# A change to a kernel

A Trainium2 kernel in Tile. Each change is traced through the code before it is run; then its result is given, and at the end why.

## The inputs

From the reference program:

~~~python
kernel_name = 'mk_gps_d1_gnn_r16_3d0857'
~~~

The reference program's inputs, by name, type and shape:

~~~text
x: float32 [3125, 256]
src: int32 [100000]
dst: int32 [100000]
edge_attr_3: float32 [100000, 3]
L0_gnn_W1: float32 [256, 259]
L0_gnn_b1: float32 [256]
L0_gnn_W2: float32 [256, 512]
L0_mix_Wq: float32 [4, 256, 256]
L0_mix_Wk: float32 [4, 256, 256]
L0_mix_Wv: float32 [4, 256, 256]
L0_mix_Wo: float32 [4, 256, 256]
L0_mix_bo: float32 [4, 256]
L0_mix_ln1_g: float32 [4, 256]
L0_mix_ln1_b: float32 [4, 256]
L0_mix_W1: float32 [4, 256, 1024]
L0_mix_b1: float32 [4, 1024]
L0_mix_W2: float32 [4, 1024, 256]
L0_mix_b2: float32 [4, 256]
L0_mix_ln2_g: float32 [4, 256]
L0_mix_ln2_b: float32 [4, 256]
L0_ffn_gate_w: float32 [256, 16]
L0_ffn_gate_b: float32 [16]
L0_ffn_w1: float32 [16, 256, 512]
L0_ffn_b1: float32 [16, 512]
L0_ffn_w2: float32 [16, 512, 256]
L0_ffn_b2: float32 [16, 256]
L0_ffn_gamma: float32 [256]
L0_ffn_beta: float32 [256]
~~~

## The kernel

This version passes the check below. Parts that the changes do not touch are left out, as marked.

~~~python
from contextlib import ExitStack
import concourse.bass as bass
import concourse.tile as tile
from concourse import mybir
from concourse.masks import make_identity
from concourse._compat import with_exitstack
F32 = mybir.dt.float32
I32 = mybir.dt.int32
AF = mybir.ActivationFunctionType
ALU = mybir.AluOpType
AX = mybir.AxisListType
PSUM = bass.MemoryType.PSUM
DRAM = bass.MemoryType.DRAM
N = 3125
D = 256
P = 128
TP = 125
NT = N // TP
KC = D // P
NE = 100000
NCH = (NE + P - 1) // P
G = 8
NG = (NCH + G - 1) // G
NCP = NG * G
S = 4
SC = G // S
W = P // S
NS = NG * S
ROWS = 26 * P
DEPTH = 4
HEADS = 8
DH = D // HEADS
FF = 1024
NF = FF // P
BLOCKS = [range(0, 4), range(4, 8), range(8, 12), range(12, 16), range(16, 20), range(20, 23),
          range(23, NT)]
BT = 4
E = 16
K = 2
EF = 512
NEF = EF // P
ST = 2 * P
CAPT = (N + ST - 1) // ST
CAP = (CAPT + 1) * ST
NST = (K * N + E * (ST - 1)) // ST
GB = 5
EW = KC * EF + NEF * D + NEF + D
EPS = 1e-5
def rows_bcast(ap, parts):
    return bass.AP(tensor=ap.tensor, offset=ap.offset, ap=[[0, parts], [1, ap.shape[-1]]])
def groups(n, size):
    return [range(i, min(i + size, n)) for i in range(0, n, size)]
@with_exitstack
def gps_layer(ctx: ExitStack, tc: tile.TileContext, a, out):
    nc = tc.nc
    def cols(t0, n=1):
        return slice(t0 * TP, (t0 + n) * TP)
    consts = ctx.enter_context(tc.tile_pool(name="consts", bufs=1))
    ident = consts.tile([P, P], F32, name="ident")
    make_identity(nc, ident)
    xm = consts.tile([TP, NT, D], F32, name="xm")
    mv = consts.tile([TP, NT, 2], F32, name="mv")
    rstd = consts.tile([TP, NT], F32, name="rstd")
    def stats(pool, src, t):
        st = pool.tile([TP, 6], F32, tag="bnst", name="bnst", bufs=3)
        nc.vector.bn_stats(st, src)
        nc.vector.bn_aggr(mv[:, t, :], st)
    rs_v = consts.tile([TP, NT], F32, name="rs_v")
    rs_u = consts.tile([TP, NT], F32, name="rs_u")
    def rsqrt(dst, v, u):
        nc.vector.tensor_scalar(u.bitcast(I32), v.bitcast(I32), 1, None, op0=ALU.logical_shift_right)
        nc.vector.tensor_scalar(dst.bitcast(I32), u.bitcast(I32), -1.0, float(0x5f3759df),
                                op0=ALU.mult, op1=ALU.add)
        for _ in range(3):
            nc.vector.scalar_tensor_tensor(u, v, -0.5, dst, op0=ALU.mult, op1=ALU.mult)
            nc.vector.tensor_mul(u, u, dst)
            nc.vector.scalar_tensor_tensor(dst, u, 1.5, dst, op0=ALU.add, op1=ALU.mult)
    def finish_stats(r):
        rs = slice(r[0], r[-1] + 1)
        nc.vector.tensor_scalar(rs_v[:, rs], mv[:, rs, 1], EPS, None, op0=ALU.add)
        rsqrt(rstd[:, rs], rs_v[:, rs], rs_u[:, rs])
    def normalize(dst, src, t):
        nc.vector.tensor_scalar(dst, src, mv[:, t, 0:1], rstd[:, t:t + 1],
                                op0=ALU.subtract, op1=ALU.mult)
    with ExitStack() as ph:
        big = ph.enter_context(tc.tile_pool(name="big", bufs=1))
        wts = ph.enter_context(tc.tile_pool(name="wts", bufs=1))
        tmp = ph.enter_context(tc.tile_pool(name="tmp", bufs=1))
        edge = ph.enter_context(tc.tile_pool(name="edge", bufs=2))
        dram = ph.enter_context(tc.tile_pool(name="dram", bufs=1, space=DRAM))
        psum = ph.enter_context(tc.tile_pool(name="psum", bufs=5, space=PSUM))
        ps_w = ph.enter_context(tc.tile_pool(name="ps_w", bufs=1, space=PSUM))
        ps_s = ph.enter_context(tc.tile_pool(name="ps_s", bufs=1, space=PSUM))
        def mm_tile(name):
            return psum.tile([P, 512], F32, tag="mm", name=name)
        def transposed(src, n, name):
            ps = mm_tile(name).rearrange("p (c m) -> p c m", c=KC)
            for c in range(KC):
                for i in range(n):
                    nc.tensor.transpose(ps[:, c, i * TP:(i + 1) * TP], src[:, i, c * P:(c + 1) * P],
                                        ident[:TP, :TP])
            return ps[:, :, :n * TP]
        qT = big.tile([P, KC, N], F32, name="qT")
        hNT = big.tile([P, KC, N + W], F32, name="hNT")
        lnp = consts.tile([P, DEPTH, 4, KC], F32, name="lnp")
        ffb = consts.tile([P, DEPTH, NF], F32, name="ffb")
        onesr = consts.tile([1, P], F32, name="onesr")
        nc.vector.memset(onesr, 1.0)
        bmask = consts.tile([P, P], F32, name="bmask")
# ... lines 110 to 112 left out
        xh1s = [big.tile([TP, BT, D + 1], F32, name=f"xh1_{i}") for i in range(2)]
        for xh1 in xh1s:
            nc.vector.memset(xh1[:, :, D:], 1.0)
        msum = big.tile([P, KC, D + 1], F32, name="msum")
        kmax = [big.tile([P, KC], F32, name=f"kmax{i}") for i in range(2)]
        src_i = edge.tile([P, NCP], I32, name="src_i", bufs=1)
        dst_i = edge.tile([P, NCP], I32, tag="gat", name="dst_i", bufs=4)
        drel = edge.tile([P, NCP], F32, name="drel", bufs=1)
        slot = edge.tile([P, W], F32, name="slot", bufs=1)
        base_i = edge.tile([1, NS], I32, name="base_i", bufs=1)
        far_i = edge.tile([1, 1], I32, name="far_i", bufs=1)
        w1h = wts.tile([P, KC, D], F32, tag="wo", name="w1h")
        w1w = edge.tile([64, D], F32, name="w1w", bufs=1)
        b1 = tmp.tile([TP, D], F32, tag="b2", name="b1")
        proj = dram.tile([N, D], F32, name="proj")
        xnT_d = dram.tile([P, KC, N], F32, name="xnT_d")
        nc.gpsimd.memset(hNT, 0.0)
        xv = a["x"].rearrange("(t p) d -> p t d", p=TP)
        for r in BLOCKS:
            nc.sync.dma_start(xm[:, r[0]:r[-1] + 1, :], xv[:, r[0]:r[-1] + 1, :])
        nc.sync.dma_start(w1h, a["gnn_W1h"].rearrange("(c p) n -> p c n", p=P))
        for b in range(2):
            nc.sync.dma_start(w1w[b * 32:b * 32 + 3, :], a["gnn_W1w"])
        nc.sync.dma_start(b1, rows_bcast(a["gnn_b1"], TP))
        nc.sync.dma_start(src_i, a["src_c"])
        nc.sync.dma_start(dst_i, a["dst_c"])
        nc.sync.dma_start(lnp, a["mix_ln"])
        nc.sync.dma_start(ffb, a["mix_b1"])
        wt = {}
        def load(l, *names):
            for k in names:
                rows, n = a["mix_" + k].shape[1:]
                wt[k] = wts.tile([P, rows // P, n], F32, tag=k.lower(), name="w" + k.lower())
                nc.sync.dma_start(wt[k], a["mix_" + k][l].rearrange("(c p) n -> p c n", p=P))
        load(0, "Wk", "Wq", "Wv")
        nc.gpsimd.iota(slot, pattern=[[1, W]], base=0, channel_multiplier=0,
                       allow_small_or_imprecise_dtypes=True)
        nc.vector.tensor_copy(drel, dst_i)
        strips = drel.rearrange("p (g j) -> p g j", j=SC)
        least = edge.tile([P, NS], F32, name="least", bufs=1)
        nc.vector.tensor_reduce(least, strips, axis=AX.X, op=ALU.min)
        lcol = edge.tile([P, 1], F32, name="lcol", bufs=1)
        for s0 in range(0, NS, NG):
            part = least[:, s0:s0 + NG]
            ps = mm_tile("least_ps")[:NG, :P]
            nc.tensor.transpose(ps, part, ident)
            nc.vector.tensor_reduce(lcol[:NG], ps, axis=AX.X, op=ALU.min)
            ps = mm_tile("base_ps")[:, :NG]
            nc.tensor.transpose(ps, lcol[:NG].to_broadcast([NG, P]), ident[:NG, :NG])
            nc.vector.tensor_copy(part, ps)
        nc.vector.tensor_copy(base_i, least[:1, :])
        nc.vector.tensor_tensor(strips, strips, least[:, :, None].to_broadcast([P, NS, SC]),
                                op=ALU.subtract)
        for p0, p1 in ((NE % P, 2 * (NE % P)), (2 * (NE % P), P)):
            nc.vector.memset(drel[p0:p1, NCH - 1:NCH], -1.0)
        nc.vector.memset(drel[:, NCH:], -1.0)
        most = edge.tile([P, 1], F32, name="most", bufs=1)
        nc.vector.tensor_reduce(most, drel, axis=AX.X, op=ALU.max)
        ps = mm_tile("most_ps")[:1, :P]
        nc.tensor.transpose(ps, most, ident)
        nc.vector.tensor_reduce(most[:1], ps, axis=AX.X, op=ALU.max)
        nc.vector.tensor_scalar(far_i, most[:1], float(W), None, op0=ALU.is_ge)
        for r in BLOCKS:
# ... lines 176 to 180 left out
            xnT = tmp.tile([P, KC, BT * TP], F32, tag="hT", name="xnT", bufs=2)
            for q in groups(len(r), 2):
                t0, n, o = r[q[0]], len(q), q[0] * TP
                ps = transposed(xm[:, t0:t0 + n, :], n, "xnT_ps")
                nc.scalar.copy(xnT[:, :, o:o + n * TP], ps)
            nc.sync.dma_start(xnT_d[:, :, cols(r[0], len(r))], xnT[:, :, :len(r) * TP])
            for q in groups(len(r), 2):
                t0, n, o = r[q[0]], len(q), q[0]
                pp = mm_tile("proj_ps")[:TP].rearrange("p (i d) -> p i d", d=D)
                for i in range(n):
                    for c in range(KC):
                        nc.tensor.matmul(pp[:, i, :], xnT[:, c, cols(o + i)], w1h[:, c, :],
                                         start=(c == 0), stop=(c == KC - 1))
                pj = tmp.tile([TP, 2, D], F32, tag="pj", name="pj", bufs=2)
                nc.vector.tensor_add(pj[:, :n, :], pp[:, :n, :],
                                     b1[:, None, :].to_broadcast([TP, n, D]))
                nc.sync.dma_start(proj[t0 * TP:(t0 + n) * TP, :].rearrange("(i p) d -> p i d", p=TP),
                                  pj[:, :n, :])
        def load_half(q):
            gat = edge.tile([P, G // 2, D], F32, name="gat", bufs=4)
            ea = edge.tile([64, SC * P], F32, name="ea")
            for b in range(2):
                e0 = (2 * q + b) * SC * P
                nc.sync.dma_start(ea[b * 32:b * 32 + 3, :], a["eaT"][:, e0:e0 + SC * P])
            for j in range(G // 2):
                c = q * (G // 2) + j
                nc.gpsimd.indirect_dma_start(
                    out=gat[:, j, :], out_offset=None, in_=proj,
                    in_offset=bass.IndirectOffsetOnAxis(ap=src_i[:, c:c + 1], axis=0))
            return gat, ea
        bases = []
        NH = 2 * NG
        def edges():
            ahead = [load_half(0), load_half(1)]
            pq = hot = osb = prev = None
            for q in range(NH + 2):
                if osb is not None:
                    g = q // 2 - 1
                    pt = mm_tile("win_ps")[:, :KC * P].rearrange("p (c m) -> p c m", c=KC)
                    for c in range(KC):
                        nc.tensor.transpose(pt[:, c, :], osb[:, c * P:(c + 1) * P], ident)
                    for s in range(S):
                        win = hNT[:, :, bass.ds(bases[g * S + s], W)]
                        nc.vector.tensor_add(win, win, pt[:, :, s * W:(s + 1) * W])
                    osb = None
                if prev is not None:
                    g, h = divmod(q - 1, 2)
                    if h == 0:
                        pq = ps_s.tile([P, D], F32, name="pq")
                        hot = edge.tile([P, G, W], F32, name="hot")
                        nc.vector.tensor_tensor(hot, slot[:, None, :].to_broadcast([P, G, W]),
                                                drel[:, g * G:(g + 1) * G, None].to_broadcast([P, G, W]),
                                                op=ALU.is_equal)
                    for i in range(SC):
                        for b in range(2):
                            s = 2 * h + b
                            nc.tensor.matmul(pq[s * W:(s + 1) * W, :], hot[:, s * SC + i, :],
                                             prev[:, b * SC + i, :], start=(i == 0), stop=(i == SC - 1))
                    if h == 1:
                        osb = edge.tile([P, D], F32, name="osb")
                        nc.scalar.copy(osb, pq)
                    prev = None
                if q < NH:
                    if q % 4 == 0:
                        s0 = q * S // 2
                        bases.extend(nc.values_load_multi_w_load_instructions(
                            base_i[:, s0:min(s0 + 2 * S, NS)], engines=[mybir.EngineType.DVE], min_val=0,
                            max_val=N - 1, skip_runtime_bounds_check_because="a dst is a node")[1])
                    gat, ea = ahead.pop(0)
                    if q + 2 < NH:
                        ahead.append(load_half(q + 2))
                    pw = ps_w.tile([P, 2, SC, D], F32, name="pw")
                    for i in range(SC):
                        for b in range(2):
                            nc.tensor.matmul(pw[:, b, i, :], ea[b * 32:b * 32 + 3, i * P:(i + 1) * P],
                                             w1w[b * 32:b * 32 + 3, :], start=True, stop=True)
                    for b in range(2):
                        msg = gat[:, b * SC:(b + 1) * SC, :]
                        nc.vector.tensor_add(msg, msg, pw[:, b])
                        nc.scalar.activation(msg, msg, AF.Relu)
                    prev = gat
                yield
        scale = float(DH) ** -0.25
        NB = len(BLOCKS)
        edge_steps = edges()
        total = NT * (DEPTH * (4 * D + 2 * TP * KC + 2 * P * KC + 2 * (D + 1) + 2 * D) + DEPTH *
                      (2 * D + P * KC + 2 * NF * TP + NF * D))
        credit = 0.0
        def worked(columns):
            nonlocal credit
            credit += columns * (NH + 2) / total
            while credit >= 1.0:
                credit -= 1.0
                next(edge_steps, None)
        def affine(dst, ps, l, which):
            nc.scalar.activation(dst[:, 0, :], ps[:, 0, :], AF.Identity,
                                 scale=lnp[:, l, which, 0:1], bias=lnp[:, l, which + 1, 0:1])
            nc.vector.tensor_scalar(dst[:, 1, :], ps[:, 1, :], lnp[:, l, which, 1:2],
                                    lnp[:, l, which + 1, 1:2], op0=ALU.mult, op1=ALU.add)
        def pairs(b):
            r = BLOCKS[b]
            return [(r[q[0]], q[0], len(q)) for q in groups(len(r), 2)]
        st = {}
        def stage_stats(b):
            for t in BLOCKS[b]:
                stats(tmp, xm[:, t, :], t)
        def stage_ln1(b):
            r = BLOCKS[b]
            finish_stats(r)
            xh1 = xh1s[b % 2]
            for i, t in enumerate(r):
                normalize(xh1[:, i, :D], xm[:, t, :], t)
        def stage_t1(l, b):
            hT = tmp.tile([P, KC, BT * TP], F32, tag="hT", name="hT", bufs=2)
            st["hT", b] = hT
            for t0, o, n in pairs(b):
                ps = transposed(xh1s[b % 2][:, o:o + n, :D], n, "hT_ps")
                affine(hT[:, :, cols(o, n)], ps, l, 0)
                worked(n * KC * P)
        def stage_k(l, b):
            hT, m = st["hT", b], len(BLOCKS[b]) * TP
            old, new = kmax[(b + 1) % 2], kmax[b % 2]
            here = new if b == 0 else tmp.tile([P, KC], F32, name="here", bufs=2)
            pss = []
            for c in range(KC):
                ps = mm_tile("k_ps")[:, :m]
                for h in range(KC):
                    nc.tensor.matmul(ps, wt["Wk"][:, h, c * P:(c + 1) * P], hT[:, h, :m],
                                     start=(h == 0), stop=(h == KC - 1))
                nc.vector.tensor_reduce(here[:, c:c + 1], ps, axis=AX.X, op=ALU.max)
                pss.append(ps)
            if b > 0:
                nc.vector.tensor_max(new, here, old)
                alpha = tmp.tile([P, KC], F32, name="alpha", bufs=2)
# ... lines 315 to 317 left out
            neg = tmp.tile([P, KC], F32, name="neg", bufs=2)
            nc.vector.tensor_scalar(neg, new, -scale, None, op0=ALU.mult)
            ekT = tmp.tile([P, KC, BT * TP], F32, name="ekT")
# ... lines 321 to 324 left out
        def stage_q(l, b):
            hT = st["hT", b]
            qs = tmp.tile([TP, BT, D], F32, name="qs")
            st["qs", b] = qs
            for t0, o, n in pairs(b):
                ps = mm_tile("q_ps")[:TP].rearrange("p (i d) -> p i d", d=D)
                for i in range(n):
                    for c in range(KC):
# ... lines 333 to 336 left out
                qm = tmp.tile([TP, 2 * HEADS], F32, name="qm", bufs=2)[:, :n * HEADS]
                qr = tmp.tile([TP, 2 * HEADS], F32, name="qr", bufs=2)[:, :n * HEADS]
                nc.vector.tensor_reduce(qm, qv, axis=AX.X, op=ALU.max)
                nc.vector.tensor_sub(qf, qv, qm[:, :, None].to_broadcast([TP, n * HEADS, DH]))
                nc.scalar.activation(qs[:, o:o + n, :], qs[:, o:o + n, :], AF.Exp, scale=scale)
                nc.vector.tensor_reduce(qr, qf, axis=AX.X, op=ALU.add)
                nc.vector.reciprocal(qr, qr)
                nc.vector.tensor_mul(qf, qf, qr[:, :, None].to_broadcast([TP, n * HEADS, DH]))
                worked(n * KC * D)
        def stage_ek(l, b):
            ekT, r = st["ekT", b], BLOCKS[b]
            ek = tmp.tile([TP, BT, D], F32, name="ek")
            st["ek", b] = ek
            for t0, o, n in pairs(b):
                ps = mm_tile("ek_ps")[:TP].rearrange("p (i d) -> p i d", d=D)
                for i in range(n):
                    for c in range(KC):
                        nc.tensor.transpose(ps[:, i, c * P:(c + 1) * P], ekT[:, c, cols(o + i)], ident)
                nc.scalar.copy(ek[:, o:o + n, :], ps[:, :n, :])
                worked(n * KC * P)
        def stage_qT(l, b):
            for t0, o, n in pairs(b):
                ps = transposed(st["qs", b][:, o:o + n, :], n, "qT_ps")
                nc.scalar.copy(qT[:, :, cols(t0, n)], ps)
                worked(n * KC * P)
        def stage_m(l, b):
            n = len(BLOCKS[b])
            for c in range(KC):
                ps = mm_tile("m_ps")[:, :D + 1]
                for i in range(n):
                    nc.tensor.matmul(ps, st["ek", b][:, i, c * P:(c + 1) * P], xh1s[b % 2][:, i, :],
# ... lines 368 to 375 left out
        def context(l):
            nonlocal mo
            bo = tmp.tile([P, D], F32, name="bo")
            nc.sync.dma_start(bo, rows_bcast(a["mix_bo"][l], P))
            mean = tmp.tile([P, KC, D], F32, name="mean")
            ksr = tmp.tile([P, KC], F32, name="ksr")
# ... lines 382 to 389 left out
            meanT = tmp.tile([P, KC, D], F32, name="meanT")
# ... lines 391 to 398 left out
            ctxT = tmp.tile([P, KC, P], F32, name="ctxT")
# ... lines 400 to 402 left out
            mo = tmp.tile([P, KC, D], F32, name="mo")
# ... lines 404 to 407 left out
        def stage_y(l, b):
            for t0, o, n in pairs(b):
                ps = mm_tile("y_ps")[:TP].rearrange("p (i d) -> p i d", d=D)
                for i in range(n):
                    for c in range(KC):
                        nc.tensor.matmul(ps[:, i, :], qT[:, c, cols(t0 + i)], mo[:, c, :],
                                         start=(c == 0), stop=(c == KC - 1))
                xs = xm[:, t0:t0 + n, :]
                nc.vector.tensor_add(xs, xs, ps[:, :n, :])
                for t in range(t0, t0 + n):
                    stats(tmp, xm[:, t, :], t)
                worked(n * KC * D)
        def stage_ln2(b):
            r = BLOCKS[b]
            finish_stats(r)
            xh = tmp.tile([TP, BT, D], F32, name="xh")
            st["xh", b] = xh
            for i, t in enumerate(r):
                normalize(xh[:, i, :], xm[:, t, :], t)
            xs = xm[:, r[0]:r[-1] + 1, :]
            nc.gpsimd.tensor_add(xs, xs, b2[:, None, :].to_broadcast([TP, len(r), D]))
        def stage_t2(l, b):
            h2T = tmp.tile([P, KC, BT * TP], F32, name="h2T")
            st["h2T", b] = h2T
            for t0, o, n in pairs(b):
                ps = transposed(st["xh", b][:, o:o + n, :], n, "h2T_ps")
                affine(h2T[:, :, cols(o, n)], ps, l, 2)
                worked(n * KC * P)
        def stage_f1(l, b):
            m = len(BLOCKS[b]) * TP
            gT = tmp.tile([P, NF, BT * TP], F32, name="gT")
            st["gT", b] = gT
            for f in range(NF):
                ps = mm_tile("f1_ps")[:, :m]
                for c in range(KC):
                    nc.tensor.matmul(ps, wt["W1"][:, c, f * P:(f + 1) * P], st["h2T", b][:, c, :m],
                                     start=(c == 0), stop=(c == KC - 1))
                nc.scalar.activation(gT[:, f, :m], ps, AF.Gelu, bias=ffb[:, l, f:f + 1])
                worked(KC * m)
        def stage_f2(l, b):
            for t0, o, n in pairs(b):
                ps = mm_tile("f2_ps")[:TP].rearrange("p (i d) -> p i d", d=D)
                for i in range(n):
                    for f in range(NF):
                        nc.tensor.matmul(ps[:, i, :], st["gT", b][:, f, cols(o + i)], wt["W2"][:, f, :],
                                         start=(f == 0), stop=(f == NF - 1))
                    worked(NF * D)
                xs = xm[:, t0:t0 + n, :]
                nc.vector.tensor_add(xs, xs, ps[:, :n, :])
        mo = b2 = None
        with tc.manual_schedule(engines={mybir.EngineType.PE, mybir.EngineType.Activation, mybir.EngineType.Pool}):
# ... lines 459 to 471 left out
            for l in range(DEPTH):
                more = l + 1 < DEPTH
                load(l, "Wo", "W1", "W2")
                b2 = tmp.tile([TP, D], F32, name="b2")
# ... lines 476 to 518 left out
        def any_order():
            table = dram.tile([ROWS, D], F32, name="table")
            before = edge.tile([P, P], F32, tag="least", name="before", bufs=1)
            spare = edge.tile([P, 1], F32, name="spare", bufs=1)
            nc.vector.memset(before, 1.0)
            nc.gpsimd.affine_select(out=before, in_=before, compare_op=ALU.is_gt, fill=0.0, base=0,
                                    pattern=[[-1, P]], channel_multiplier=1)
            nc.gpsimd.iota(spare, pattern=[[0, 1]], base=N, channel_multiplier=1,
                           allow_small_or_imprecise_dtypes=True)
            nc.vector.memset(hNT, 0.0)
            for k in range(ROWS // P):
                nc.sync.dma_start(table[k * P:(k + 1) * P, :], hNT[:, 0, :D])
            def chunk(e0, n):
                si = edge.tile([P, 1], I32, name="si")
                di = edge.tile([P, 1], I32, name="di")
                df = edge.tile([P, 1], F32, name="df")
                cnt = edge.tile([P, 1], F32, name="cnt")
                tgt = edge.tile([P, 1], F32, name="tgt")
                idx = edge.tile([P, 1], I32, name="idx")
                drow = edge.tile([1, P], I32, name="drow", bufs=1)
                ea = edge.tile([64, SC * P], F32, name="ea")
                same = edge.tile([P, 2, P], F32, tag="hot", name="same")
                gat = edge.tile([P, G // 2, D], F32, name="gat", bufs=4)
                osb = edge.tile([P, D], F32, name="osb")
                ds = bass.ds(e0, n)
                nc.sync.dma_start(si[:n], a["src"][ds].rearrange("(p o) -> p o", o=1))
                nc.sync.dma_start(di[:n], a["dst"][ds].rearrange("(p o) -> p o", o=1))
                nc.sync.dma_start(drow[:1, :n], a["dst"][ds].rearrange("(o p) -> o p", o=1))
                nc.sync.dma_start(ea[:3, :n], a["eaT"][:, ds])
                nc.gpsimd.indirect_dma_start(
                    out=gat[:n, 0, :], out_offset=None, in_=proj,
                    in_offset=bass.IndirectOffsetOnAxis(ap=si[:n], axis=0))
                nc.vector.tensor_copy(df[:n], di[:n])
                nc.vector.tensor_copy(gat[:1, 1, :n], drow[:1, :n])
                ps = mm_tile("row_ps")
                nc.tensor.matmul(ps[:n, :n], onesr[:1, :n], gat[:1, 1, :n], start=True, stop=True)
                nc.vector.tensor_scalar(same[:n, 0, :n], ps[:n, :n], df[:n], None, op0=ALU.is_equal)
                nc.vector.scalar_tensor_tensor(same[:n, 1, :n], same[:n, 0, :n], 1.0, before[:n, :n],
                                               op0=ALU.mult, op1=ALU.mult, accum_out=cnt[:n])
                nc.vector.tensor_scalar(tgt[:n], df[:n], -1.0, spare[:n], op0=ALU.mult, op1=ALU.add)
                nc.vector.scalar_tensor_tensor(tgt[:n], cnt[:n], 0.0, tgt[:n], op0=ALU.is_gt, op1=ALU.mult)
                nc.vector.tensor_add(idx[:n], tgt[:n], df[:n])
                pw = ps_w.tile([P, 2, SC, D], F32, name="pw")
                nc.tensor.matmul(pw[:n, 0, 0, :], ea[:3, :n], w1w[:3], start=True, stop=True)
                nc.vector.tensor_add(gat[:n, 0, :], gat[:n, 0, :], pw[:n, 0, 0, :])
                nc.scalar.activation(gat[:n, 0, :], gat[:n, 0, :], AF.Relu)
                nc.tensor.matmul(pw[:n, 1, 0, :], same[:n, 0, :n], gat[:n, 0, :], start=True, stop=True)
                nc.scalar.copy(osb[:n, :], pw[:n, 1, 0, :])
                nc.gpsimd.indirect_dma_start(
                    out=table, out_offset=bass.IndirectOffsetOnAxis(ap=idx[:n], axis=0),
                    in_=osb[:n, :], in_offset=None, compute_op=ALU.add)
            with tc.For_i(0, NE - NE % P, P) as e0:
                chunk(e0, P)
            chunk(NE - NE % P, NE % P)
            for t in range(NT):
                gat = edge.tile([P, G // 2, D], F32, name="gat", bufs=4)
                nc.sync.dma_start(gat[:TP, :1, :], table[t * TP:(t + 1) * TP, None, :])
                nc.vector.tensor_copy(hNT[:, :, cols(t)], transposed(gat[:TP, :1, :], 1, "tab_ps"))
        far = nc.values_load(far_i, min_val=0, max_val=1,
                             skip_runtime_bounds_check_because="the result of a comparison")
        with tc.If(far > 0):
            any_order()
        w2g = wts.tile([P, 2 * KC, D], F32, tag="w1", name="w2g")
        nc.sync.dma_start(w2g, a["gnn_W2"].rearrange("(c p) n -> p c n", p=P))
        for r in BLOCKS:
            xnT = tmp.tile([P, KC, BT * TP], F32, tag="hT", name="xnT", bufs=2)
            nc.sync.dma_start(xnT[:, :, :len(r) * TP], xnT_d[:, :, cols(r[0], len(r))])
            xr = tmp.tile([TP, BT, D], F32, tag="ek", name="xr")
            nc.sync.dma_start(xr[:, :len(r), :], xv[:, r[0]:r[-1] + 1, :])
            xs = xm[:, r[0]:r[-1] + 1, :]
            nc.gpsimd.tensor_add(xs, xs, xr[:, :len(r), :])
            hl = tmp.tile([TP, BT, D], F32, tag="qs", name="hl")
            ss = tmp.tile([TP, BT], F32, name="ss", bufs=2)
            for q in groups(len(r), 2):
                t0, n, o = r[q[0]], len(q), q[0]
                ps = mm_tile("h_ps")[:TP].rearrange("p (i d) -> p i d", d=D)
                for i in range(n):
                    for c in range(KC):
                        nc.tensor.matmul(ps[:, i, :], xnT[:, c, cols(o + i)], w2g[:, c, :],
                                         start=(c == 0), stop=False)
                    for c in range(KC):
                        nc.tensor.matmul(ps[:, i, :], hNT[:, c, cols(t0 + i)], w2g[:, KC + c, :],
                                         start=False, stop=(c == KC - 1))
                nc.scalar.activation(hl[:, o:o + n, :], ps[:, :n, :], AF.Relu)
                for i in range(o, o + n):
                    sq = tmp.tile([TP, D], F32, tag="pj", name="sq", bufs=2)
                    nc.vector.scalar_tensor_tensor(sq, hl[:, i, :], 1.0, hl[:, i, :], op0=ALU.mult,
                                                   op1=ALU.mult, accum_out=ss[:, i:i + 1])
            ss = ss[:, :len(r)]
            rn = tmp.tile([TP, 2, BT], F32, name="rn", bufs=2)[:, :, :len(r)]
# ... lines 609 to 615 left out
    with ExitStack() as ph:
        big = ph.enter_context(tc.tile_pool(name="big2", bufs=1))
        wts = ph.enter_context(tc.tile_pool(name="wts2", bufs=3))
        tmp = ph.enter_context(tc.tile_pool(name="tmp2", bufs=2))
        dram = ph.enter_context(tc.tile_pool(name="dram2", bufs=1, space=DRAM))
        ps_f = ph.enter_context(tc.tile_pool(name="ps_f", bufs=4, space=PSUM))
        psum = ph.enter_context(tc.tile_pool(name="psum2", bufs=4, space=PSUM))
        def mm_tile(name):
            return psum.tile([P, 512], F32, tag="mm", name=name)
        def transposed(src, n, name):
            ps = mm_tile(name).rearrange("p (c m) -> p c m", c=KC)
            for c in range(KC):
                for i in range(n):
                    nc.tensor.transpose(ps[:, c, i * TP:(i + 1) * TP], src[:, i, c * P:(c + 1) * P],
                                        ident[:TP, :TP])
            return ps[:, :, :n * TP]
        acc = big.tile([TP, NT, D], F32, name="acc")
        gw = big.tile([P, KC, E], F32, name="gw")
        gb = big.tile([TP, E], F32, name="gb")
        gamma = big.tile([TP, D], F32, name="gamma")
        beta = big.tile([TP, D], F32, name="beta")
# ... lines 637 to 640 left out
        nodes = dram.tile([E * CAP, D], F32, name="nodes")
        outs = dram.tile([NST * ST, D], F32, name="outs")
        eid = big.tile([TP, E], F32, name="eid")
        nc.gpsimd.iota(eid, pattern=[[1, E]], base=0, channel_multiplier=0,
                       allow_small_or_imprecise_dtypes=True)
        earlier = big.tile([TP, TP], F32, name="earlier")
        nc.vector.memset(earlier, 1.0)
        nc.gpsimd.affine_select(out=earlier, in_=earlier, compare_op=ALU.is_gt, fill=0.0, base=0,
                                pattern=[[1, TP]], channel_multiplier=-1)
        every = big.tile([TP, TP], F32, name="every")
        nc.vector.memset(every, 1.0)
        lps = ps_f.tile([P, 512], F32, tag="fm", name="l_ps")[:TP, :NT * E].rearrange(
            "p (t e) -> p t e", e=E)
        finish_stats(range(NT))
        for g, r in enumerate(groups(NT, 2)):
# ... lines 656 to 658 left out
            xs = xm[:, t0:t0 + n, :]
            nc.gpsimd.tensor_add(xs, xs, beta[:, None, :].to_broadcast([TP, n, D]))
            ps = transposed(acc[:, t0:t0 + n, :], n, "yT_ps")
            yT = tmp.tile([P, KC, 2 * TP], F32, name="yT")
            if g % 2:
                nc.vector.tensor_copy(yT[:, :, :n * TP], ps)
            else:
                nc.scalar.copy(yT[:, :, :n * TP], ps)
            for i, t in enumerate(r):
                for c in range(KC):
                    nc.tensor.matmul(lps[:, t, :], yT[:, c, i * TP:(i + 1) * TP], gw[:, c, :],
                                     start=(c == 0), stop=(c == KC - 1))
        lg = big.tile([TP, NT, E], F32, name="lg")
        top = big.tile([TP, NT, 8], F32, name="top")
        which = big.tile([TP, NT, 8], mybir.dt.uint32, name="which")
        whichf = big.tile([TP, NT, K], F32, name="whichf")
        hot = big.tile([TP, NT * K, E], F32, name="hot")
        sel = big.tile([TP, NT, E], F32, name="sel")
        run = big.tile([TP, NT + 1, E], F32, name="run")
        pos = big.tile([TP, NT, E], F32, name="pos")
        gate = big.tile([TP, NT, K], F32, name="gate")
        gsum = big.tile([TP, NT], F32, name="gsum")
        at_f = big.tile([TP, NT * K], F32, name="at_f")
        at = big.tile([TP, NT * K], I32, name="at")
        nc.vector.tensor_scalar(run[:, 0, :], eid, float(CAP), None, op0=ALU.mult)
        for r in groups(NT, GB):
            t0, n = r[0], len(r)
            tt, kk = slice(t0, t0 + n), slice(t0 * K, (t0 + n) * K)
            nc.vector.tensor_add(lg[:, tt, :], lps[:, tt, :], gb[:, None, :].to_broadcast([TP, n, E]))
            for t in r:
                nc.vector.max(top[:, t, :], lg[:, t, :])
                nc.vector.max_index(which[:, t, :], top[:, t, :], lg[:, t, :])
            nc.vector.tensor_copy(whichf[:, tt, :], which[:, tt, :K])
            wf = whichf[:, tt, :].rearrange("p t k -> p (t k)")
            nc.vector.tensor_tensor(hot[:, kk, :], eid[:, None, :].to_broadcast([TP, n * K, E]),
                                    wf[:, :, None].to_broadcast([TP, n * K, E]), op=ALU.is_equal)
            hk = hot[:, kk, :].rearrange("p (t k) e -> p t k e", k=K)
            nc.vector.tensor_add(sel[:, tt, :], hk[:, :, 0, :], hk[:, :, 1, :])
            ps = mm_tile("rank_ps")[:TP, :2 * GB * E].rearrange("p (b t e) -> p b t e", b=2, e=E)
            nc.tensor.matmul(ps[:, 0, :n, :], earlier, sel[:, tt, :], start=True, stop=True)
            nc.tensor.matmul(ps[:, 1, :n, :], every, sel[:, tt, :], start=True, stop=True)
            for i, t in enumerate(r):
                nc.vector.tensor_add(run[:, t + 1, :], run[:, t, :], ps[:, 1, i, :])
            nc.vector.tensor_add(pos[:, tt, :], run[:, tt, :], ps[:, 0, :n, :])
            mine = tmp.tile([TP, GB, K, E], F32, name="mine")
# ... lines 704 to 720 left out
        cnt = big.tile([TP, E], F32, name="cnt")
        cnt_i = big.tile([TP, E], I32, name="cnt_i")
        upto = big.tile([TP, E], F32, name="upto")
        one = big.tile([TP, E], F32, name="one")
        shift = big.tile([TP, E], F32, name="shift")
# ... lines 726 to 730 left out
        nc.vector.tensor_tensor_scan(upto, one, cnt, 0.0, op0=ALU.mult, op1=ALU.add)
# ... lines 732 to 734 left out
        tid = big.tile([1, NST], F32, name="tid")
        done = big.tile([1, NST, E], F32, name="done")
        tile_e = big.tile([1, NST], F32, name="tile_e")
        tile_r = big.tile([1, NST], F32, name="tile_r")
        tile_i = big.tile([1, 2, NST], I32, name="tile_i")
# ... lines 740 to 743 left out
        nc.vector.tensor_reduce(tile_e, done, axis=AX.X, op=ALU.add)
        nc.vector.tensor_scalar(tile_e, tile_e, float(E - 1), None, op0=ALU.min)
        nc.vector.tensor_mul(done, done, cnt[:1, None, :].to_broadcast([1, NST, E]))
        nc.vector.tensor_reduce(tile_r, done, axis=AX.X, op=ALU.add)
# ... lines 748 to 754 left out
        mine = big.tile([TP, NT * K, E], F32, name="mine2")
        back_f = big.tile([TP, NT * K], F32, name="back_f")
        back = big.tile([TP, NT * K], I32, name="back")
        nc.vector.tensor_mul(mine, hot, shift[:, None, :].to_broadcast([TP, NT * K, E]))
        nc.vector.tensor_reduce(back_f, mine, axis=AX.X, op=ALU.add)
        nc.vector.tensor_add(back, back_f, at_f)
        SP = [mybir.EngineType.SP]
        end_i = big.tile([1, E], I32, name="end_i")
        zero = big.tile([P, 2, D], F32, name="zero")
        nc.gpsimd.memset(zero, 0.0)
        nc.vector.tensor_copy(end_i, run[:1, NT, :])
        for e0 in range(0, E, 8):
# ... lines 767 to 775 left out
        def load_tile(i):
# ... lines 777 to 784 left out
            ew = wts.tile([P, EW], F32, name="ew")
            yg = wts.tile([P, 2, D], F32, name="yg")
# ... lines 787 to 790 left out
        ahead = [load_tile(0), load_tile(1)]
        for i in range(NST):
# ... lines 793 to 803 left out
            ygT = tmp.tile([P, KC, ST], F32, name="ygT")
            nc.scalar.copy(ygT, ps)
            hs = tmp.tile([P, NEF, ST], F32, name="hs")
            for f0 in range(0, NEF, 2):
                ps = ps_f.tile([P, 512], F32, tag="fm", name="e1_ps").rearrange("p (f m) -> p f m", f=2)
# ... lines 809 to 821 left out
            o = tmp.tile([P, 2, D], F32, name="o", bufs=3)
            nc.vector.tensor_add(o, ps, eb2[:, None, :].to_broadcast([P, 2, D]))
            nc.scalar.dma_start(outs[i * ST:(i + 1) * ST, :].rearrange("(i p) d -> p i d", p=P), o)
        for t in range(NT):
            for k in range(K):
                og = tmp.tile([TP, D], F32, name="og", bufs=6)
# ... lines 828 to 848 left out
    def chunked(v):
        return np.concatenate([v, np.repeat(v[-1:], fill)]).reshape(NCP, P).T
    def per_partition(v):
        w = v.reshape(*v.shape[:-1], -1, P)
        return np.moveaxis(w, -1, 0)
# ... lines 854 to 867 left out
    def by_partition(w):
        return np.moveaxis(w.reshape(E, -1, P, w.shape[-1]), 2, 1).reshape(E, P, -1)
# ... lines 870 to 873 left out
def kernel(**inputs):
    import concourse.bacc as bacc
    from concourse.bass_utils import run_bass_kernel_spmd
    nc = bacc.Bacc("TRN2", target_bir_lowering=False, num_devices=1)
    arrays = device_arrays(inputs)
    aps = {k: nc.dram_tensor(k, v.shape, mybir.dt.from_np(v.dtype), kind="ExternalInput").ap()
           for k, v in arrays.items()}
    out = nc.dram_tensor("out", (N, D), F32, kind="ExternalOutput").ap()
    with tile.TileContext(nc) as tc:
        gps_layer(tc, aps, out)
    r = run_bass_kernel_spmd(nc, [arrays], core_ids=[0])
    return r.results[0]["out"]
~~~

## The check

Each version is built for the chip and then run in the instruction-level simulator with its race detector on. The run must end, and the outputs must be finite and agree with the reference within bounds. A version can fail by a data race, a semaphore race, a deadlock, NaN or inf, wrong values, a read of memory that it has not written, or a refusal by the build. The simulator fills memory that was never written with NaN and refuses most reads of bytes that still belong to an earlier tile. Tile gives a tile its slot at its first write; tiles of one tag take their slots in the order in which the code first writes them, while other ready work may be reordered; a deadlock over slots is found when the kernel is built.

## Change 1, to the kernel above

~~~diff
--- before.py
+++ after.py
@@ -88,8 +88,7 @@
         tmp = ph.enter_context(tc.tile_pool(name="tmp", bufs=1))
         edge = ph.enter_context(tc.tile_pool(name="edge", bufs=2))
         dram = ph.enter_context(tc.tile_pool(name="dram", bufs=1, space=DRAM))
-        psum = ph.enter_context(tc.tile_pool(name="psum", bufs=5, space=PSUM))
-        ps_w = ph.enter_context(tc.tile_pool(name="ps_w", bufs=1, space=PSUM))
+        psum = ph.enter_context(tc.tile_pool(name="psum", bufs=7, space=PSUM))
         ps_s = ph.enter_context(tc.tile_pool(name="ps_s", bufs=1, space=PSUM))
         def mm_tile(name):
             return psum.tile([P, 512], F32, tag="mm", name=name)
@@ -116,13 +115,13 @@
         msum = big.tile([P, KC, D + 1], F32, name="msum")
         kmax = [big.tile([P, KC], F32, name=f"kmax{i}") for i in range(2)]
         src_i = edge.tile([P, NCP], I32, name="src_i", bufs=1)
-        dst_i = edge.tile([P, NCP], I32, tag="gat", name="dst_i", bufs=4)
+        dst_i = edge.tile([P, NCP], I32, tag="gat", name="dst_i", bufs=6)
         drel = edge.tile([P, NCP], F32, name="drel", bufs=1)
         slot = edge.tile([P, W], F32, name="slot", bufs=1)
         base_i = edge.tile([1, NS], I32, name="base_i", bufs=1)
         far_i = edge.tile([1, 1], I32, name="far_i", bufs=1)
         w1h = wts.tile([P, KC, D], F32, tag="wo", name="w1h")
-        w1w = edge.tile([64, D], F32, name="w1w", bufs=1)
+        w1w = edge.tile([P, D], F32, name="w1w", bufs=1)
         b1 = tmp.tile([TP, D], F32, tag="b2", name="b1")
         proj = dram.tile([N, D], F32, name="proj")
         xnT_d = dram.tile([P, KC, N], F32, name="xnT_d")
@@ -131,8 +130,8 @@
         for r in BLOCKS:
             nc.sync.dma_start(xm[:, r[0]:r[-1] + 1, :], xv[:, r[0]:r[-1] + 1, :])
         nc.sync.dma_start(w1h, a["gnn_W1h"].rearrange("(c p) n -> p c n", p=P))
-        for b in range(2):
-            nc.sync.dma_start(w1w[b * 32:b * 32 + 3, :], a["gnn_W1w"])
+        for s in range(S):
+            nc.sync.dma_start(w1w[s * W:s * W + 3, :], a["gnn_W1w"])
         nc.sync.dma_start(b1, rows_bcast(a["gnn_b1"], TP))
         nc.sync.dma_start(src_i, a["src_c"])
         nc.sync.dma_start(dst_i, a["dst_c"])
@@ -191,74 +190,74 @@
                     for c in range(KC):
                         nc.tensor.matmul(pp[:, i, :], xnT[:, c, cols(o + i)], w1h[:, c, :],
                                          start=(c == 0), stop=(c == KC - 1))
-                pj = tmp.tile([TP, 2, D], F32, tag="pj", name="pj", bufs=2)
+                pj = tmp.tile([TP, 2, D], F32, tag="pj", name="pj")
                 nc.vector.tensor_add(pj[:, :n, :], pp[:, :n, :],
                                      b1[:, None, :].to_broadcast([TP, n, D]))
                 nc.sync.dma_start(proj[t0 * TP:(t0 + n) * TP, :].rearrange("(i p) d -> p i d", p=TP),
                                   pj[:, :n, :])
-        def load_half(q):
-            gat = edge.tile([P, G // 2, D], F32, name="gat", bufs=4)
-            ea = edge.tile([64, SC * P], F32, name="ea")
-            for b in range(2):
-                e0 = (2 * q + b) * SC * P
-                nc.sync.dma_start(ea[b * 32:b * 32 + 3, :], a["eaT"][:, e0:e0 + SC * P])
-            for j in range(G // 2):
-                c = q * (G // 2) + j
-                nc.gpsimd.indirect_dma_start(
-                    out=gat[:, j, :], out_offset=None, in_=proj,
-                    in_offset=bass.IndirectOffsetOnAxis(ap=src_i[:, c:c + 1], axis=0))
-            return gat, ea
+        def load_group(g):
+            ea = edge.tile([P, SC * P], F32, name="ea")
+            for s in range(S):
+                e0 = (g * S + s) * SC * P
+                nc.sync.dma_start(ea[s * W:s * W + 3, :], a["eaT"][:, e0:e0 + SC * P])
+            gats = []
+            for h in range(2):
+                gat = edge.tile([P, 2, SC, D], F32, name="gat", bufs=6)
+                gats.append(gat)
+                for b in range(2):
+                    for i in range(SC):
+                        c = g * G + (2 * h + b) * SC + i
+                        nc.gpsimd.indirect_dma_start(
+                            out=gat[:, b, i, :], out_offset=None, in_=proj,
+                            in_offset=bass.IndirectOffsetOnAxis(ap=src_i[:, c:c + 1], axis=0))
+            return gats, ea
         bases = []
-        NH = 2 * NG
         def edges():
-            ahead = [load_half(0), load_half(1)]
-            pq = hot = osb = prev = None
-            for q in range(NH + 2):
+            ahead = load_group(0)
+            osb = prev = None
+            for g in range(NG + 2):
                 if osb is not None:
-                    g = q // 2 - 1
                     pt = mm_tile("win_ps")[:, :KC * P].rearrange("p (c m) -> p c m", c=KC)
                     for c in range(KC):
                         nc.tensor.transpose(pt[:, c, :], osb[:, c * P:(c + 1) * P], ident)
                     for s in range(S):
-                        win = hNT[:, :, bass.ds(bases[g * S + s], W)]
+                        win = hNT[:, :, bass.ds(bases[(g - 2) * S + s], W)]
                         nc.vector.tensor_add(win, win, pt[:, :, s * W:(s + 1) * W])
                     osb = None
                 if prev is not None:
-                    g, h = divmod(q - 1, 2)
-                    if h == 0:
-                        pq = ps_s.tile([P, D], F32, name="pq")
-                        hot = edge.tile([P, G, W], F32, name="hot")
-                        nc.vector.tensor_tensor(hot, slot[:, None, :].to_broadcast([P, G, W]),
-                                                drel[:, g * G:(g + 1) * G, None].to_broadcast([P, G, W]),
-                                                op=ALU.is_equal)
+                    pq = ps_s.tile([P, D], F32, name="pq")
                     for i in range(SC):
-                        for b in range(2):
-                            s = 2 * h + b
+                        for s in range(S):
                             nc.tensor.matmul(pq[s * W:(s + 1) * W, :], hot[:, s * SC + i, :],
-                                             prev[:, b * SC + i, :], start=(i == 0), stop=(i == SC - 1))
-                    if h == 1:
-                        osb = edge.tile([P, D], F32, name="osb")
-                        nc.scalar.copy(osb, pq)
+                                             prev[s // 2][:, s % 2, i, :], start=(i == 0),
+                                             stop=(i == SC - 1))
+                    osb = edge.tile([P, D], F32, name="osb")
+                    nc.scalar.copy(osb, pq)
                     prev = None
-                if q < NH:
-                    if q % 4 == 0:
-                        s0 = q * S // 2
+                yield
+                if g < NG:
+                    if g % 2 == 0:
                         bases.extend(nc.values_load_multi_w_load_instructions(
-                            base_i[:, s0:min(s0 + 2 * S, NS)], engines=[mybir.EngineType.DVE], min_val=0,
-                            max_val=N - 1, skip_runtime_bounds_check_because="a dst is a node")[1])
-                    gat, ea = ahead.pop(0)
-                    if q + 2 < NH:
-                        ahead.append(load_half(q + 2))
-                    pw = ps_w.tile([P, 2, SC, D], F32, name="pw")
+                            base_i[:, g * S:min((g + 2) * S, NS)], engines=[mybir.EngineType.DVE],
+                            min_val=0, max_val=N - 1,
+                            skip_runtime_bounds_check_because="a dst is a node")[1])
+                    gats, ea = ahead
+                    pws = [mm_tile("pw").rearrange("p (i d) -> p i d", i=SC) for _ in range(S)]
                     for i in range(SC):
-                        for b in range(2):
-                            nc.tensor.matmul(pw[:, b, i, :], ea[b * 32:b * 32 + 3, i * P:(i + 1) * P],
-                                             w1w[b * 32:b * 32 + 3, :], start=True, stop=True)
-                    for b in range(2):
-                        msg = gat[:, b * SC:(b + 1) * SC, :]
-                        nc.vector.tensor_add(msg, msg, pw[:, b])
+                        for s in range(S):
+                            nc.tensor.matmul(pws[s][:, i, :], ea[s * W:s * W + 3, i * P:(i + 1) * P],
+                                             w1w[s * W:s * W + 3, :], start=True, stop=True)
+                    for s in range(S):
+                        msg = gats[s // 2][:, s % 2]
+                        nc.vector.tensor_add(msg, msg, pws[s])
                         nc.scalar.activation(msg, msg, AF.Relu)
-                    prev = gat
+                    hot = edge.tile([P, G, W], F32, name="hot")
+                    nc.vector.tensor_tensor(hot, slot[:, None, :].to_broadcast([P, G, W]),
+                                            drel[:, g * G:(g + 1) * G, None].to_broadcast([P, G, W]),
+                                            op=ALU.is_equal)
+                    prev = gats
+                    if g + 1 < NG:
+                        ahead = load_group(g + 1)
                 yield
         scale = float(DH) ** -0.25
         NB = len(BLOCKS)
@@ -268,7 +267,7 @@
         credit = 0.0
         def worked(columns):
             nonlocal credit
-            credit += columns * (NH + 2) / total
+            credit += columns * 2 * (NG + 2) / total
             while credit >= 1.0:
                 credit -= 1.0
                 next(edge_steps, None)
@@ -536,9 +535,9 @@
                 tgt = edge.tile([P, 1], F32, name="tgt")
                 idx = edge.tile([P, 1], I32, name="idx")
                 drow = edge.tile([1, P], I32, name="drow", bufs=1)
-                ea = edge.tile([64, SC * P], F32, name="ea")
+                ea = edge.tile([P, SC * P], F32, name="ea")
                 same = edge.tile([P, 2, P], F32, tag="hot", name="same")
-                gat = edge.tile([P, G // 2, D], F32, name="gat", bufs=4)
+                gat = edge.tile([P, G // 2, D], F32, name="gat", bufs=6)
                 osb = edge.tile([P, D], F32, name="osb")
                 ds = bass.ds(e0, n)
                 nc.sync.dma_start(si[:n], a["src"][ds].rearrange("(p o) -> p o", o=1))
@@ -558,12 +557,12 @@
                 nc.vector.tensor_scalar(tgt[:n], df[:n], -1.0, spare[:n], op0=ALU.mult, op1=ALU.add)
                 nc.vector.scalar_tensor_tensor(tgt[:n], cnt[:n], 0.0, tgt[:n], op0=ALU.is_gt, op1=ALU.mult)
                 nc.vector.tensor_add(idx[:n], tgt[:n], df[:n])
-                pw = ps_w.tile([P, 2, SC, D], F32, name="pw")
-                nc.tensor.matmul(pw[:n, 0, 0, :], ea[:3, :n], w1w[:3], start=True, stop=True)
-                nc.vector.tensor_add(gat[:n, 0, :], gat[:n, 0, :], pw[:n, 0, 0, :])
+                pw = mm_tile("pw").rearrange("p (i d) -> p i d", i=2)
+                nc.tensor.matmul(pw[:n, 0, :], ea[:3, :n], w1w[:3], start=True, stop=True)
+                nc.vector.tensor_add(gat[:n, 0, :], gat[:n, 0, :], pw[:n, 0, :])
                 nc.scalar.activation(gat[:n, 0, :], gat[:n, 0, :], AF.Relu)
-                nc.tensor.matmul(pw[:n, 1, 0, :], same[:n, 0, :n], gat[:n, 0, :], start=True, stop=True)
-                nc.scalar.copy(osb[:n, :], pw[:n, 1, 0, :])
+                nc.tensor.matmul(pw[:n, 1, :], same[:n, 0, :n], gat[:n, 0, :], start=True, stop=True)
+                nc.scalar.copy(osb[:n, :], pw[:n, 1, :])
                 nc.gpsimd.indirect_dma_start(
                     out=table, out_offset=bass.IndirectOffsetOnAxis(ap=idx[:n], axis=0),
                     in_=osb[:n, :], in_offset=None, compute_op=ALU.add)
@@ -571,7 +570,7 @@
                 chunk(e0, P)
             chunk(NE - NE % P, NE % P)
             for t in range(NT):
-                gat = edge.tile([P, G // 2, D], F32, name="gat", bufs=4)
+                gat = edge.tile([P, G // 2, D], F32, name="gat", bufs=6)
                 nc.sync.dma_start(gat[:TP, :1, :], table[t * TP:(t + 1) * TP, None, :])
                 nc.vector.tensor_copy(hNT[:, :, cols(t)], transposed(gat[:TP, :1, :], 1, "tab_ps"))
         far = nc.values_load(far_i, min_val=0, max_val=1,
@@ -601,7 +600,7 @@
                                          start=False, stop=(c == KC - 1))
                 nc.scalar.activation(hl[:, o:o + n, :], ps[:, :n, :], AF.Relu)
                 for i in range(o, o + n):
-                    sq = tmp.tile([TP, D], F32, tag="pj", name="sq", bufs=2)
+                    sq = tmp.tile([TP, D], F32, tag="pj", name="sq")
                     nc.vector.scalar_tensor_tensor(sq, hl[:, i, :], 1.0, hl[:, i, :], op0=ALU.mult,
                                                    op1=ALU.mult, accum_out=ss[:, i:i + 1])
             ss = ss[:, :len(r)]
~~~

### Trace

1. Hunks in order.
- Pools: `ps_w` removed, `psum` bufs 5 to 7, tag "mm".
- `dst_i`, tag "gat", bufs 4 to 6.
- `w1w` grows to [128, 256], loaded at partitions 0, 32, 64, 96.
- `pj` drops `bufs=2`, so tag "pj" has one slot.
- `load_group`: `ea` [128, 256], four DMAs; two `gat` tiles [128, 2, 2, 256], eight gathers.
- `edges`: one trip per group, two yields; `pq` filled in one step; four `pws` on tag "mm"; `hot` built with the messages; `bases` indexed by g-2.
- `worked`: factor `2 * (NG + 2)`.
- `any_order`: `ea`, `gat` follow; `pw` is an "mm" tile viewed [128, 2, 256].
- `sq`: tag "pj", one slot.

2. Constants. NCH = 782, NG = 98, NCP = 784, SC = 2, W = 32, NS = 392. Old steps: NH + 2 = 198. New: 2 x 100 = 200. The difference comes from two drain trips that now yield twice each; `credit` uses the same 200 as the generator yields.

3. Names in left-out lines. `NH` is deleted. Its printed uses, in `edges` and `worked`, are rewritten. The diff has no hunk in lines 459 to 471 or 476 to 518, which are left out together with parts of context, stage_k, stage_m and stage_q; their content is not guessed. The drain of `edge_steps` is among the unprinted lines.

4. PSUM space. Before: 5 + `pw` (2 x 2 x 256 x 4 B = 4096 B, two banks) + `pq` (1024 B, padded to one bank) = 8. After: 7 + 1 = 8. Eight banks fit exactly.

5. SBUF space, bytes per partition. Growth: tag "gat" two more slots of 4096 B, +8192; tag "pj" one slot fewer, -2048. `ea` and `w1w` stay 1024 B per partition, reserved on all partitions in both shapes. Net +6144. Printed tiles before the change:
- consts: ident 512, xm 25600, mv 200, rstd, rs_v, rs_u 300, lnp 128, ffb 128, onesr 512, bmask 512: about 27900.
- big: qT 25000, hNT 2 x 3157 x 4 = 25256, xh1s 2 x 4112, msum 2056: about 60600.
- wts: four tags of 2048, w1 8192, w2 8192: 24576.
- tmp: hT 8000, pj 4096, b2 1024, ekT 4000, qs 4096, ek 4096, bo 1024, mean 2048, meanT 2048, ctxT 1024, mo 2048, xh 4096, h2T 4000, gT 16000, small tiles about 600: about 58200.
- edge: src_i 3136, gat 16384, drel 3136, slot 128, base_i 1568, w1w 1024, least 1568, ea 2048, hot 2048, osb 2048, drow 512, small about 400: about 34000.
Sum about 205300, after the change about 211400. The Trainium skill, SBUF — State Buffer, gives 224 KiB active less 16 KiB scratch, 212992 B. The margin is near 1500 B for padding and unprinted tiles. The printed tiles fit; the total cannot be closed further.

6. Indices. Trip g = 0: edge columns e0 = s x 256 for s = 0..3, chunks c = (2h + b) x 2 + i = 0..7. Strip s = 2h + b sits at `gats[s // 2][:, s % 2]`; its chunk i takes `ea[s*W:s*W+3, i*P:(i+1)*P]`, edge (8g + 2s + i) x 128, which equals c x 128. Trip g = 50: c = 400..407, e0 = 51200 + 256 s = 400 x 128 + 256 s. Last, g = 97: c up to 783 < 784, e0 + 256 = 392 x 256 = 100352, the same end as old q = 195, b = 1. `hot[:, s * SC + i, :]` is drel column 8g + 2s + i, the same chunk.

7. `bases`. Is the entry present when read? Trip g even extends by strips 4g..4g+7; g = 96 loads 384..391, `min` gives 392. Group k is multiplied into `pq` in trip k+1 and added in trip k+2 through `bases[(g - 2) * S + s]` = 4k + s, loaded at trip k or k-1. Last read: g = 99, index 391. Register lifetimes: the batch of trip 0 ends in trip 3; the batch of trip 4 is loaded after that, so at most two batches of eight are live.

8. Row tiles. `pws[s]` contracts K = 3 from partition 32 s. The Trainium skill, TensorE: Matmul & The Clock Gate, allows row positions 0, 32, 64, 96 matching the operands' start; `ea` and `w1w` both start at `s * W`. Can two row tiles write one bank? Each s owns its own [128, 512] tile, a full bank, and live tiles do not share a bank. The two writes i = 0, 1 into `pws[s]` come from one row tile, disjoint columns, each `start=True, stop=True`; the second clears bits only, and column block 0 keeps its data for `tensor_add(msg, msg, pws[s])`. Only rows `s*W:s*W+3` are read, exactly those the DMAs write.

9. `pq` accumulation. Four groups are now open together in one bank, partitions 0-31, 32-63, 64-95, 96-127. The Trainium skill, PSUM — Partial Sum Buffer, states that a first matmul clears bits only on the quadrants it writes, so groups in different quadrants are independent. All four starts come at i = 0, accumulates at i = 1. `nc.scalar.copy(osb, pq)` reads all 128 partitions, each written.

10. `hot` is now written in trip g's second half and read in trip g+1's first half; the next assignment follows that read. Two slots cover it, and `drel` is finished before the first step.

11. Slot deadlock? Tag "mm": a second-half step needs four slots. Yields occur inside `worked`, which in the printed stages follows the consumer of the stage's tile, except in `stage_f2`, where one `f2_ps` is open; `stage_k` holds `pss`, two tiles. 4 + 2 = 6 <= 7. Each `pws[s]` is freed by the DVE add, which needs the gathers and `ea` loads of group g, issued a trip earlier, and the two matmuls into `pws[s]`. Tag "gat": trip g holds groups g and g+1, four tiles; group g-1 was released by the matmuls of the first half; six slots suffice. Tag "ea": group g is read before `load_group(g + 1)`, two slots. Tag "pj", one slot: the next add waits for the `proj` store, which waits on no later instruction.

12. `any_order`. `pw[:n, 0, :]` (row tile 0, K = 3) and `pw[:n, 1, :]` (K = n) now share a bank. The second matmul reads `gat[:n, 0, :]` after the add and Relu, and the add reads the first product, so the writes are ordered by data. Its start clears bits after block 0 was consumed.

13. Weighing. No printed line yields a race, wrong index or slot cycle. The remaining risk, first met at build, is SBUF space with a thin margin. The riskiest new access is the four row-tiled matmuls, closed by `pws = [mm_tile("pw")... for _ in range(S)]`. The forecast is a pass.

Verdict before the run: it passes the check (chance of passing: 66 in 100).

### Result

The version passed the check.

## Why change 1 passed

A near version failed with a data race:

~~~text
PsumBankConflict: PSUM bank conflict (core 0): PE WRITE(pw_699) and the earlier PE WRITE(pw_699) both use PSUM bank 5, partitions 0-31, and nothing orders them: the earlier instruction is PE instruction #126 and engine PE is only synchronized with PE instructions through #117. PSUM collision: two Tensor Engine matmuls from different row tiles (stationary operands at SBUF partitions 0 and 64, tiling mode 32x128) write the same PSUM bank quadrant (partitions 0-127 and 0-127) without ordering. The PE array runs different row tiles of one tiling mode concurrently; on trn2 this is NRT error 1004 (PSUM_COLLISION) at 4 or more fp32 columns per matmul and silently wrong sums at 1-2 columns.
[cut]
~~~

From that version to this one (the hunks that bear on the fault; 6 others are left out):

~~~diff
--- before.py
+++ after.py
@@ -89,6 +89,5 @@
         edge = ph.enter_context(tc.tile_pool(name="edge", bufs=2))
         dram = ph.enter_context(tc.tile_pool(name="dram", bufs=1, space=DRAM))
-        psum = ph.enter_context(tc.tile_pool(name="psum", bufs=5, space=PSUM))
-        ps_w = ph.enter_context(tc.tile_pool(name="ps_w", bufs=1, space=PSUM))
+        psum = ph.enter_context(tc.tile_pool(name="psum", bufs=7, space=PSUM))
         ps_s = ph.enter_context(tc.tile_pool(name="ps_s", bufs=1, space=PSUM))
         def mm_tile(name):
@@ -192,76 +191,72 @@
                         nc.tensor.matmul(pp[:, i, :], xnT[:, c, cols(o + i)], w1h[:, c, :],
                                          start=(c == 0), stop=(c == KC - 1))
-                pj = tmp.tile([TP, 2, D], F32, tag="pj", name="pj", bufs=2)
+                pj = tmp.tile([TP, 2, D], F32, tag="pj", name="pj")
                 nc.vector.tensor_add(pj[:, :n, :], pp[:, :n, :],
                                      b1[:, None, :].to_broadcast([TP, n, D]))
                 nc.sync.dma_start(proj[t0 * TP:(t0 + n) * TP, :].rearrange("(i p) d -> p i d", p=TP),
                                   pj[:, :n, :])
-        place = [0, 2, 1, 3]
-        def load_half(q):
-            nonlocal ea
-            g, h = divmod(q, 2)
-            gat = edge.tile([P, S, D], F32, name="gat", bufs=4)
-            if h == 0:
-                ea = edge.tile([P, SC * P], F32, name="ea", bufs=3)
-                for s in range(S):
-                    e0 = (g * G + s * SC) * P
-                    nc.sync.dma_start(ea[s * W:s * W + 3, :], a["eaT"][:, e0:e0 + SC * P])
+        def load_group(g):
+            ea = edge.tile([P, SC * P], F32, name="ea")
             for s in range(S):
-                c = g * G + s * SC + h
-                nc.gpsimd.indirect_dma_start(
-                    out=gat[:, place[s], :], out_offset=None, in_=proj,
-                    in_offset=bass.IndirectOffsetOnAxis(ap=src_i[:, c:c + 1], axis=0))
-            return gat, ea
-        ea = None
+                e0 = (g * S + s) * SC * P
+                nc.sync.dma_start(ea[s * W:s * W + 3, :], a["eaT"][:, e0:e0 + SC * P])
+            gats = []
+            for h in range(2):
+                gat = edge.tile([P, 2, SC, D], F32, name="gat", bufs=6)
+                gats.append(gat)
+                for b in range(2):
+                    for i in range(SC):
+                        c = g * G + (2 * h + b) * SC + i
+                        nc.gpsimd.indirect_dma_start(
+                            out=gat[:, b, i, :], out_offset=None, in_=proj,
+                            in_offset=bass.IndirectOffsetOnAxis(ap=src_i[:, c:c + 1], axis=0))
+            return gats, ea
         bases = []
-        NH = 2 * NG
         def edges():
-            ahead = [load_half(0), load_half(1)]
-            pq = hot = osb = prev = None
-            for q in range(NH + 2):
+            ahead = load_group(0)
+            osb = prev = None
+            for g in range(NG + 2):
                 if osb is not None:
-                    g = q // 2 - 1
                     pt = mm_tile("win_ps")[:, :KC * P].rearrange("p (c m) -> p c m", c=KC)
                     for c in range(KC):
                         nc.tensor.transpose(pt[:, c, :], osb[:, c * P:(c + 1) * P], ident)
                     for s in range(S):
-                        win = hNT[:, :, bass.ds(bases[g * S + s], W)]
+                        win = hNT[:, :, bass.ds(bases[(g - 2) * S + s], W)]
                         nc.vector.tensor_add(win, win, pt[:, :, s * W:(s + 1) * W])
                     osb = None
                 if prev is not None:
-                    g, h = divmod(q - 1, 2)
-                    if h == 0:
-                        pq = ps_s.tile([P, D], F32, name="pq")
-                        hot = edge.tile([P, G, W], F32, name="hot")
-                        nc.vector.tensor_tensor(hot, slot[:, None, :].to_broadcast([P, G, W]),
-                                                drel[:, g * G:(g + 1) * G, None].to_broadcast([P, G, W]),
-                                                op=ALU.is_equal)
+                    pq = ps_s.tile([P, D], F32, name="pq")
+                    for i in range(SC):
+                        for s in range(S):
+                            nc.tensor.matmul(pq[s * W:(s + 1) * W, :], hot[:, s * SC + i, :],
+                                             prev[s // 2][:, s % 2, i, :], start=(i == 0),
+                                             stop=(i == SC - 1))
+                    osb = edge.tile([P, D], F32, name="osb")
+                    nc.scalar.copy(osb, pq)
+                    prev = None
+                yield
+                if g < NG:
+                    if g % 2 == 0:
+                        bases.extend(nc.values_load_multi_w_load_instructions(
+                            base_i[:, g * S:min((g + 2) * S, NS)], engines=[mybir.EngineType.DVE],
+                            min_val=0, max_val=N - 1,
+                            skip_runtime_bounds_check_because="a dst is a node")[1])
+                    gats, ea = ahead
+                    pws = [mm_tile("pw").rearrange("p (i d) -> p i d", i=SC) for _ in range(S)]
+                    for i in range(SC):
+                        for s in range(S):
+                            nc.tensor.matmul(pws[s][:, i, :], ea[s * W:s * W + 3, i * P:(i + 1) * P],
+                                             w1w[s * W:s * W + 3, :], start=True, stop=True)
                     for s in range(S):
-                        nc.tensor.matmul(pq[s * W:(s + 1) * W, :], hot[:, s * SC + h, :],
-                                         prev[:, place[s], :], start=(h == 0), stop=(h == 1))
-                    if h == 1:
-                        osb = edge.tile([P, D], F32, name="osb")
-                        nc.scalar.copy(osb, pq)
-                    prev = None
-                if q < NH:
-                    if q % 4 == 0:
-                        s0 = q * S // 2
-                        bases.extend(nc.values_load_multi_w_load_instructions(
-                            base_i[:, s0:min(s0 + 2 * S, NS)], engines=[mybir.EngineType.DVE], min_val=0,
-                            max_val=N - 1, skip_runtime_bounds_check_because="a dst is a node")[1])
-                    gat, eah = ahead.pop(0)
-                    if q + 2 < NH:
-                        ahead.append(load_half(q + 2))
-                    pw = ps_w.tile([P, 2, S // 2, D], F32, name="pw")
-                    h = q % 2
-                    for s in range(S):
-                        nc.tensor.matmul(pw[:, place[s] // 2, place[s] % 2, :],
-                                         eah[s * W:s * W + 3, h * P:(h + 1) * P],
-                                         w1w[s * W:s * W + 3, :], start=True, stop=True)
-                    for b in range(2):
-                        msg = gat[:, b * 2:(b + 1) * 2, :]
-                        nc.vector.tensor_add(msg, msg, pw[:, b])
+                        msg = gats[s // 2][:, s % 2]
+                        nc.vector.tensor_add(msg, msg, pws[s])
                         nc.scalar.activation(msg, msg, AF.Relu)
-                    prev = gat
+                    hot = edge.tile([P, G, W], F32, name="hot")
+                    nc.vector.tensor_tensor(hot, slot[:, None, :].to_broadcast([P, G, W]),
+                                            drel[:, g * G:(g + 1) * G, None].to_broadcast([P, G, W]),
+                                            op=ALU.is_equal)
+                    prev = gats
+                    if g + 1 < NG:
+                        ahead = load_group(g + 1)
                 yield
         scale = float(DH) ** -0.25
~~~

The change runs four K = 3 matmuls from row tiles 0, 32, 64 and 96 back to back, with operands `ea[s * W:s * W + 3, ...]` and `w1w[s * W:s * W + 3, :]`. The message states the deciding rule: different row tiles of one tiling mode run concurrently and must not write one bank quadrant unordered.

The line that keeps it right is `pws = [mm_tile("pw").rearrange(...) for _ in range(S)]`. Each strip gets a [128, 512] fp32 tile, one full bank, and both writes into `pws[s]` come from one row tile. Removing `ps_w` and setting `bufs=7` provides those banks: 7 + 1 = 8.

The near version kept `pw = ps_w.tile([P, 2, S // 2, D], ...)`, two banks for four row tiles. With `place = [0, 2, 1, 3]`, the index `place[s] // 2` is 0 for s = 0 and s = 2. Their stationary operands start at partitions 0 and 64, the pair named for `pw_699` in bank 5. Strips 1 and 3 share the other bank the same way, which the printed message does not report.

The original kernel also used `ps_w`, but `pw[:, b, i, :]` gave each of its two row tiles its own bank. A run on the chip: not run.

The trace in hindsight. Step 8 decided it: each `s` owns a full bank, the separation the near version lacked, and step 13 named that access and its closing line. The SBUF sums of step 5 recount as stated, about 211400 of about 212,800 B, and the build settles that the thin margin suffices. Step 3 rested on left-out lines for other uses of `NH` and for the drain of `edge_steps`. Step 11 rested on left-out lines of stage_k, stage_q and stage_m for its count of six "mm" slots. The pass settles both for this build. Step 12 is settled by the run only if `far > 0`, which is not shown.

To carry over. When a change packs small-K matmuls into more row tiles, map each stationary start partition to the PSUM bank of its output. Check that no two row tiles of one tiling mode share a bank quadrant unless a wait or an explicit drain orders them.
